# A change to a kernel

A Trainium2 kernel in raw Bass. Each change is traced through the code before it is run; then its result is given, and at the end why.

## The inputs

The reference program's inputs, by name, type and shape:

~~~text
x: float32 [4, 256, 256]
ctx_2048: float32 [4, 1601, 256]
mask_BxSx4224_bf0: bool [4, 256, 528]
L0_attn_w_qkv: float32 [768, 256]
L0_attn_w_out: float32 [256, 256]
L0_xattn_wq: float32 [256, 256]
L0_xattn_wk: float32 [256, 256]
L0_xattn_wv: float32 [256, 256]
L0_xattn_wo: float32 [256, 256]
L0_ffn_w_gate: float32 [1024, 256]
L0_ffn_w_up: float32 [1024, 256]
L0_ffn_w_down: float32 [256, 1024]
L1_attn_Wq: float32 [256, 2048]
L1_attn_Wkvc: float32 [256, 64]
L1_attn_Wkdec: float32 [64, 512]
L1_attn_Wvdec: float32 [64, 512]
L1_attn_Wqrope: float32 [256, 1024]
L1_attn_Wkrope: float32 [64, 256]
L1_attn_Wo: float32 [3072, 256]
L1_xattn_Wq: float32 [256, 256]
L1_xattn_Wg: float32 [256, 256]
L1_xattn_bg: float32 [256]
L1_xattn_Wkv: float32 [512, 256]
L1_xattn_Wo: float32 [256, 256]
L1_ffn_w_gate: float32 [256, 8]
L1_ffn_w1: float32 [8, 256, 512]
L1_ffn_w3: float32 [8, 256, 512]
L1_ffn_w2: float32 [8, 512, 256]
~~~

## The kernel

This version passes the check below. Parts that the changes do not touch are left out, as marked.

~~~python
import numpy as np
import concourse.bass as bass
from concourse import mybir
from contextlib import ExitStack
F32 = mybir.dt.float32
F32R = mybir.dt.float32r
BF16 = mybir.dt.bfloat16
U32 = mybir.dt.uint32
I32 = mybir.dt.int32
ACT = mybir.ActivationFunctionType
ALU = mybir.AluOpType
AX = mybir.AxisListType.X
P = 128
B, S, E = 4, 256, 256
KT = E // P
TPB = S // P
NT = B * TPB
LN_EPS = 1e-5
H0, D0, WIN = 16, 16, 64
FILLS = 8
D0P = 32
# ... lines 22 to 33 stand in the diff
Q_EPS = 1e-5
MAGIC = 1.5 * 2.0 ** 23
H1, KV1, HD, RD, LAT = 16, 4, 128, 64, 64
RH = RD // 2
SC1 = float(HD + RD) ** -0.5
PAIRS = H1 // 2
Z_EPS = 1e-6
DX = 16
HT = P // DX
NE, TOPK, FI = 8, 2, 512
CAP = 30.0
FM = FI // P
TOKENS = B * S
TILES = TOKENS * TOPK // P + NE - 1
# ... lines 48 to 52 left out
LO, HI = 0, 1
KBANKS = (4, 5, 0, 1)
# ... lines 55 to 76 left out
def build(nc, d, xs, ys, out):
    with ExitStack() as ctx:
# ... lines 79 to 85 left out
        class Region:
            def __init__(self, base, words):
                self.base, self.words = base, words
# ... lines 89 to 91 left out
            def cut(self, *shape, dt=F32):
                n = int(np.prod(shape))
                words = -(-n // 2) if dt == BF16 else n
                assert self.at + words <= self.words, (self.at, words, self.words)
                v = arena[:, self.base + self.at:self.base + self.at + words]
                self.at += words
                if dt != F32:
                    v = v.bitcast(dt)
                names = " ".join("abcd"[:len(shape)])
                if len(shape) == 1:
                    return v
                return v.rearrange(f"p ({names}) -> p {names}", **dict(zip("abcd", shape)))
        PS = [ctx.enter_context(nc.psum_tensor(f"bank{i}", [P, 512], F32)) for i in range(8)]
# ... lines 105 to 141 left out
        arena = sb("arena", [P, N2 + N1 + N3])
        U2, U1, U3 = Region(0, N2), Region(N2, N1), Region(N2 + N1, N3)
        ctxT, ctxR = [None, None], [None, None]
        for n in (LO, HI):
            U1.start(n * SLOT)
            ctxT[n] = U1.cut(KT, CTX)
            ctxR[n] = U1.cut(CB, E + 2)
# ... lines 149 to 158 left out
        w_qr = U1.cut(KT, H1, RD)
        w_rot = U1.cut(H1, RH)
        w_f32 = U2.cut(3, 2 * FF)
        U2.start(0)
        w_oh = U2.cut(H1, E)
        qT = U3.cut(2, KT, S)
        kmask = U3.cut(2, KT, 8, S)
        sm = U3.cut(4, 4, P)
        PT = U3.cut(4, 4, P)
        U3.start(0)
        pair = lambda *shape: [U3.cut(*shape), U3.cut(*shape)]
        xq = pair(KT, S)
        xk = pair(KT, S)
        xv = pair(TPB, E)
# ... lines 173 to 181 stand in the diff
        fq = U3.cut(NT, E, dt=BF16)
        U3.start(ek_at)
        m1 = U3.cut(KT, E + 2)
        U3.start(kf_at)
        m1T = U3.cut(KT, E)
        U3.start(2560)
        fqT = U3.cut(2, KT, S, dt=BF16)
        sg = U3.cut(2, 512)
        hh = U3.cut(2, FF)
        hr = U3.cut(FF)
        hq = U3.cut(2, FF, dt=BF16)
        hqT = U3.cut(2, FF // P, P, dt=BF16)
        U3.start(0)
        cT = U3.cut(S)
        cR = U3.cut(2, TPB, LAT)
        kg = U3.cut(2, KV1, S)
        qe = U3.cut(3, 2, S)
        dp = U3.cut(6, 3, P)
        dpT = U3.cut(4, 3 * P)
        doT = U3.cut(PAIRS, S)
# ... lines 202 to 255 left out
        names = """ld_const ld_x ld_xrow ld_attn0 ld_x0 ld_x1 ld_ctxT ld_ctxR ld_ffn ld_lat ld_cbias ld_wq ld_wo ld_out
            const_set ln_var ln_rstd ln_done xT_raw xT_done
            a_q a_k0 a_k1v0 a_v12 a_q_sb a_k0_sb a_k1_sb a_v_sb a_s a_max a_exp a_rinv a_norm
            a_pt a_pt_even a_pt_odd a_o a_o_sb a_y ld_rest ld_wo0
            b_q b_k b_v b_hi b_lo c_Thi c_Tlo c_Rhi c_Rlo wk_split b_s b_max b_exp b_t b_pt_hi b_pt b_o b_o_sb b_ot b_ot_sb b_y
            x_k x_exp x_kf x_kf_hi x_kf_lo x_m1 x_m1_sb x_m1T x_m1T_sb x_kv x_kvbd
            w_abs w_sum w_scale w_round w_tern
            f_sc f_fac f_round f_q f_qT f_qT_sb f_gu f_sig f_h f_hsc f_hround f_hq f_hqT f_hqT_sb f_y
# ... lines 264 to 269 left out
            dve_step pool_step""".split()
        G = {n: sem(n) for n in names}
        y_got = ("y_got01", "y_got23", "y_got45", "y_got67")
        def r32(a):
            if a.dtype == F32R:
                return a
            at = a.offset
            if a.tensor.name == w_x1.name:
                t, rows = w_x1_split, 5 * KT * E
            else:
                at -= N2
                t, rows = U1_split, N1
                if at % (N2 + N1 + N3) >= N1:
                    t, rows, at = U3_split, N3, at - N1
            assert at < rows
            return bass.AP(t, at, [[rows, a.ap[0][1]]] + list(a.ap[1:]))
# ... lines 286 to 288 left out
        def _(sp):
            def load(dst, src, s):
                sp.dma_start(dst, src).then_inc(G[s], 16)
# ... lines 292 to 299 left out
            def load_ctxT(b):
                load(ctxT[LO], d["ctxT"][b], "ld_ctxT")
            def load_ctxR(b):
                src = d["ctx"][b]
                load(ctxR[LO][:, 0:CB - 1, 0:E], src[0:(CB - 1) * P, :].rearrange("(t p) e -> p t e", p=P), "ld_ctxR")
                load(ctxR[LO][0:CLAST, CB - 1, 0:E], src[(CB - 1) * P:CTX, :], "ld_ctxR")
# ... lines 306 to 308 left out
                load(w_x1[:, n, :, :], d[f"w_x1_{n}"], "ld_x1")
            load(bg[:, :], d["bg"], "ld_x1")
            for n in range(3):
                load(w_f32[:, n, :], d[f"w_f{n}"], "ld_ffn")
            sp.wait_ge(G["const_set"], 6)
            xs_tiles = xs.rearrange("(t p) e -> p t e", p=P)
            for at in range(0, ROWS // P, NT):
                n = min(NT, ROWS // P - at)
                load(xs_tiles[:, at:at + n, :], zeros.unsqueeze(1).broadcast_to([P, n, E]), "ld_zero")
            load(w_kvc[:, :, :], d["w_kvc"], "ld_lat")
            load(w_ki[:, :, 0:LAT], d["eye4"], "ld_lat")
            load(w_kr[:, :, :], d["w_kr"], "ld_lat")
            load(w_kd[:, :, :], d["w_kd"], "ld_lat")
            load(w_vd[:, :, :], d["w_vd"], "ld_lat")
# ... lines 323 to 332 stand in the diff
            sp.wait_ge(G["b_o"], 2 * B)
            load(w_qT, d["w_qT"], "ld_wq")
            load(w_qr, d["w_qr"], "ld_wq")
            for n in range(NE):
                if n == 0:
                    sp.wait_ge(G["d_w"], NT)
                if (n + 1) * EXP_W > N2 >= n * EXP_W:
                    sp.wait_ge(G["d_y"], B)
                    sp.wait_ge(G["d_o"], B * PAIRS)
                load(w_all[:, n, :], d["w_exp"][:, n, :], "ld_exp")
            def load_rows(i, slot):
                row = sp.value_load(table[0:1, 1, bass.ds(i, 1)], min_val=0, max_val=ROWS - P)
                sp.dma_start(xg[:, slot, :], xs[bass.ds(row, P), :]).then_inc(G[f"m_x{slot}"], 16)
            def store_rows(i, slot):
                sp.wait_ge(G["m_y_sb"], i + 1)
                sp.dma_start(ys[bass.ds(i * P, P), :], yt[:, slot, :]).then_inc(G[f"m_st{slot}"], 16)
            def m_step(i, slot, first=False, last=False):
                if not last:
                    sp.wait_ge(G["m_xT"], i + 1)
# ... lines 352 to 354 left out
            sp.wait_ge(G["r_table"], 2)
            sp.wait_ge(G["r_scat"], 16 * TOPK * NT)
# ... lines 357 to 361 left out
            with sp.Fori(1, TILES // 2 - 1) as h:
# ... lines 363 to 367 left out
            sp.wait_ge(G["m_st0"], 16 * (TILES // 2 + 1))
            sp.wait_ge(G["m_st1"], 16 * (TILES // 2))
            for t in range(NT):
                sp.wait_ge(G["ln_done"], 5 * NT + t + 1)
                sp.dma_start(out[t * P:(t + 1) * P, :], x_row[:, t, :]).then_inc(G["ld_out"], 16)
            sp.wait_ge(G["ld_out"], 16 * NT)
        @block.gpsimd
        def _(pool):
# ... lines 376 to 381 left out
            g.tensor_scalar(r32(ctxR[LO][:, :, E:E + 2]), ones[:, 0:2 * CB].rearrange("p (t c) -> p t c", t=CB), 0.0, None, ALU.mult).then_inc(G["const_set"], 1)
# ... lines 383 to 388 left out
            def rstd_of(n):
                s = n % 4
                pool.wait_ge(G["ln_var"], n + 1)
                g.tensor_scalar(rstd[:, s:s + 1], mv[:, s, 1:2], LN_EPS, None, ALU.add).then_inc(G["pool_step"], 1)
                steps[0] += 1
                pool.wait_ge(G["pool_step"], steps[0])
                g.tensor_tensor(rstd[:, s:s + 1], rstd[:, s:s + 1], mhalf[:, :], ALU.pow).then_inc(G["ln_rstd"], 1)
            for n in range(FILLS * B + 8):
                b, i = divmod(n, FILLS)
                if n < FILLS * B:
                    pool.wait_ge(G["a_rinv"], n + 1)
                    g.tensor_tensor(sm[:, n % 4, :, :], sm[:, n % 4, :, :],
                                    rinv[:, n % 8, :].unsqueeze(2).broadcast_to([P, 4, P]), ALU.mult).then_inc(G["a_norm"], 1)
                if i == 5 and b > 0:
                    for t in range(TPB):
                        rstd_of(2 * (b - 1) + t)
            pool.wait_ge(G["a_y"], B)
            pool.wait_ge(G["ld_zero"], 16 * (NE + 1))
            g.tensor_scalar(r32(ctxR[HI][:, :, E:E + 2]), ones[:, 0:2 * CB].rearrange("p (t c) -> p t c", t=CB), 1.0, None, ALU.mult).then_inc(G["const_set"], 1)
# ... lines 408 to 416 stand in the diff
                cos = cst[0:parts, C_COS:C_COS + heads * RH].rearrange("p (h r) -> p h r", h=heads)
                sin = cst[0:parts, C_SIN:C_SIN + heads * RH].rearrange("p (h r) -> p h r", h=heads)
                x1, x2 = src[:, :, 0:RH], src[:, :, RH:RD]
                o1, o2 = dst[:, :, 0:RH], dst[:, :, RH:RD]
                t = w_rot[0:parts, 0:heads, :]
                o, a1, b1, op = ((o1, x1, x2, ALU.subtract), (o2, x2, x1, ALU.add))[half]
                for dst1, p0, p1, f in ((o, a1, cos, ALU.mult), (t, b1, sin, ALU.mult), (o, o, t, op)):
                    g.tensor_tensor(dst1, p0, p1, f).then_inc(G["d_rot"], 1)
                    rots[0] += 1
                    pool.wait_ge(G["d_rot"], rots[0])
            rots = [0]
            pool.wait_ge(G["ld_lat"], 96)
            pool.wait_ge(G["ld_wq"], 32)
            for n in range(NT):
                if n < 2:
                    rotate(w_ki[:, :, LAT:P], w_kr[:, :, :], LAT, KV1, n)
                elif n < 2 + 2 * KT:
# ... lines 434 to 436 left out
            def norm_p(p):
                for h in (2 * p, 2 * p + 1):
                    pool.wait_ge(G["d_rinv"], h + 1)
                    for j, (a, z) in enumerate(((0, 1), (1, 3))):
# ... lines 441 to 464 left out
            for t in range(NT):
                for c, o in enumerate((y_lo, y_hi)):
# ... lines 467 to 471 left out
        def _(act):
            a = nc.scalar
            act.wait_ge(G["const_set"], 8)
            def xT_copy(stage, b):
                n = stage * B + b
                act.wait_ge(G["xT_raw"], n + 1)
                a.activation(xT[:, :, b * S:(b + 1) * S], PS_xT[stage][:, :].rearrange("p (k t) -> p k t", k=KT),
                             ACT.Copy).then_inc(G["xT_done"], 1)
# ... lines 480 to 499 left out
            for n in range(FILLS * B + 8):
                b, i = divmod(n, FILLS)
                if i == 0 and 0 < b < B:
                    a_keys1(b, 1)
                if n < FILLS * B:
# ... lines 505 to 507 left out
                    for h in range(4):
                        a.activation(sm[:, n % 4, h, :], PS[n % 3][:, h * P:(h + 1) * P], ACT.Exp, bias=mx[:, n % 8, h:h + 1],
                                     accum_out=rsum[:, n % 8, h:h + 1]).then_inc(G["a_exp"], 1)
                if 3 <= n < FILLS * B + 3 and n % 2 == 0:
                    act.wait_ge(G["a_pt"], n - 2)
                    a.activation(PT[:, (n - 3) % 4, :, :], PS[4][:, :].rearrange("p (h q) -> p h q", h=4),
                                 ACT.Copy).then_inc(G["a_pt_odd"], 1)
# ... lines 515 to 528 left out
            def hi(out, src, s, **k):
                a.activation(r32(out), src, ACT.Copy, **k).then_inc(G[s], 1)
            def c_split(b):
                act.wait_ge(G["ld_ctxT"], 16 * (b + 1))
                for lo, z in TCOLS:
                    hi(ctxT[HI][:, :, lo:z], ctxT[LO][:, :, lo:z], "c_Thi")
            def c_split_rows(c):
                lo, z = RBLOCKS[c]
                full = min(z, CB - 1)
                hi(ctxR[HI][:, lo:full, 0:E], ctxR[LO][:, lo:full, 0:E], "c_Rhi")
                if z == CB:
                    hi(ctxR[HI][0:CLAST, CB - 1, 0:E], ctxR[LO][0:CLAST, CB - 1, 0:E], "c_Rhi")
            def b_exp(u):
                act.wait_ge(G["b_max"], u + 1)
                for c, (lo, z) in enumerate(SCOLS):
                    a.activation(prob[:, lo:z], PS[c][:, 0:z - lo], ACT.Exp, bias=bmx[:, 4:5],
                                 accum_out=bsum[:, c:c + 1]).then_inc(G["b_exp"], 1)
            def b_probT(u, c):
                nb = 4 if c < 3 else 3
                act.wait_ge(G["b_t"], 4 * u + c + 1)
                hi(probT[HI][:, 4 * c:4 * c + nb, :], PS[4 + c % 2][:, 0:nb * P].rearrange("p (j q) -> p j q", j=nb), "b_pt_hi")
            def b_oT(u):
                act.wait_ge(G["b_ot"], u + 1)
                a.activation(xoT, PS[7 if u % 2 else 6][:, 0:KT * P].rearrange("p (k t) -> p k t", k=KT),
                             ACT.Copy).then_inc(G["b_ot_sb"], 1)
            def f_round(t):
                act.wait_ge(G["f_sc"], t + 1)
                if t > 0:
                    act.wait_ge(G["f_q"], t)
# ... lines 558 to 569 stand in the diff
            def b_split_qk(b):
                act.wait_ge(G["b_q"], b + 1)
                hi(xq[HI], PS[0][:, :].rearrange("p (k t) -> p k t", k=KT), "b_hi", scale=float(E) ** -0.5)
                act.wait_ge(G["b_k"], b + 1)
                hi(xk[HI], PS[1][:, :].rearrange("p (k t) -> p k t", k=KT), "b_hi")
            def b_split_v(b):
                act.wait_ge(G["b_v"], b + 1)
                hi(xv[HI], PS[2][:, :].rearrange("p (t e) -> p t e", t=TPB), "b_hi")
            b_split_qk(0)
            b_split_v(0)
            for b in range(B):
# ... lines 581 to 600 stand in the diff
                a.activation(m1T, PS[6][:, :].rearrange("p (k t) -> p k t", k=KT), ACT.Copy).then_inc(G["x_m1T_sb"], 1)
                b_exp(2 * b + 1)
                if b + 1 < B:
                    b_split_qk(b + 1)
                for c in range(4):
                    b_probT(2 * b + 1, c)
                if b + 1 < B:
                    c_split(b + 1)
                b_oT(2 * b)
                if b + 1 < B:
                    b_split_v(b + 1)
                if b < 3:
                    act.wait_ge(G["w_scale"], b + 1)
                    a.activation(w_f32[:, b, :], w_f32[:, b, :], ACT.Identity, scale=wsi[:, b:b + 1],
# ... lines 615 to 646 left out
            for t in range(NT + 1):
# ... lines 648 to 657 left out
                if t == 1:
                    f_round(NT - 2)
                    f_round(NT - 1)
# ... lines 661 to 672 left out
            for p in range(NP + 4):
# ... lines 674 to 679 left out
                if p < NP:
                    for h in (2 * p, 2 * p + 1):
                        for j, (lo, hi) in enumerate(((0, 1), (1, 3))):
                            if j == 0:
                                act.wait_ge(G["d_max"], 2 * h + 2)
                            a.activation(dp[:, h % 6, lo:hi, :],
                                         PS[2 + h % 2][:, lo * P:hi * P].rearrange("p (c k) -> p c k", k=P), ACT.Exp,
# ... lines 687 to 701 left out
            def e_exp(b):
                act.wait_ge(G["e_q"], b + 1)
                a.activation(eq[:, b % 2, :], PS[4 + b % 2][:, :], ACT.Exp).then_inc(G["e_exp"], 1)
# ... lines 705 to 708 left out
            def r_exp(b):
                act.wait_ge(G["r_v"], b + 1)
                a.activation(rt[:, 2 * b:2 * b + 2, :], rt2[:, 2 * b:2 * b + 2, :], ACT.Exp, scale=CAP).then_inc(G["r_exp"], 1)
# ... lines 712 to 753 left out
        def _(dve):
            v = nc.vector
            steps = [0]
            def link(ins):
                ins.then_inc(G["dve_step"], 1)
                steps[0] += 1
                dve.wait_ge(G["dve_step"], steps[0])
            def ln_begin(n, add):
                s = n % 4
                link(add(res[:, s, :]))
                link(v.bn_stats(stats[:, s, :], res[:, s, :]))
                v.bn_aggr(mv[:, s, :], stats[:, s, :]).then_inc(G["ln_var"], 1)
            def ln_end(n):
                s, t = n % 4, n % NT
                dve.wait_ge(G["ln_rstd"], n + 1)
                v.tensor_scalar(x_row[:, t, :], res[:, s, :], mv[:, s, 0:1], rstd[:, s:s + 1], ALU.subtract,
                                ALU.mult).then_inc(G["ln_done"], 1)
            def add_rows(bank, at, t):
                return lambda o: v.tensor_tensor(o, PS[bank][:, at:at + E], x_row[:, t, :], ALU.add)
# ... lines 773 to 779 left out
            for n in range(FILLS * B + 8):
                b, i = divmod(n, FILLS)
                if n < FILLS * B:
# ... lines 783 to 785 left out
                if 1 <= n <= FILLS * B:
                    dve.wait_ge(G["a_exp"], 4 * n)
                    v.reciprocal(rinv[:, (n - 1) % 8, :], rsum[:, (n - 1) % 8, :]).then_inc(G["a_rinv"], 1)
                if 3 <= n < FILLS * B + 3 and n % 2:
# ... lines 790 to 802 left out
            def lo(out, src, high, s):
                v.tensor_tensor(r32(out), src, r32(high).bitcast(F32), ALU.subtract).then_inc(G[s], 1)
            def c_split(b):
                for c, (at, z) in enumerate(TCOLS):
                    dve.wait_ge(G["c_Thi"], 4 * b + c + 1)
                    lo(ctxT[LO][:, :, at:z], ctxT[LO][:, :, at:z], ctxT[HI][:, :, at:z], "c_Tlo")
            def c_split_rows(b, c):
                at, z = RBLOCKS[c]
                full = min(z, CB - 1)
                dve.wait_ge(G["c_Rhi"], NR * b + c + 1)
                lo(ctxR[LO][:, at:full, 0:E], ctxR[LO][:, at:full, 0:E], ctxR[HI][:, at:full, 0:E], "c_Rlo")
                if z == CB:
                    dve.wait_ge(G["c_Rhi"], NR * (b + 1))
                    lo(ctxR[LO][0:CLAST, CB - 1, 0:E], ctxR[LO][0:CLAST, CB - 1, 0:E], ctxR[HI][0:CLAST, CB - 1, 0:E], "c_Rlo")
            def b_max(u):
                for c, (at, z) in enumerate(SCOLS):
# ... lines 819 to 826 left out
            def b_probT(u, c):
                nb = 4 if c < 3 else 3
                dve.wait_ge(G["b_pt_hi"], 4 * u + c + 1)
                lo(probT[LO][:, 4 * c:4 * c + nb, :], PS[4 + c % 2][:, 0:nb * P].rearrange("p (j q) -> p j q", j=nb),
                   probT[HI][:, 4 * c:4 * c + nb, :], "b_pt")
            def b_rinv(u):
                dve.wait_ge(G["b_exp"], 4 * u + 4)
                link(v.tensor_reduce(bsum[:, 4:5], bsum[:, 0:4], AX, ALU.add))
# ... lines 835 to 838 left out
            def f_scales(t):
                j = t
                dve.wait_ge(G["ln_done"], NT + t + 1)
                link(v.tensor_reduce(fs[:, j, 0:1], x_row[:, t, :], AX, ALU.max, apply_absolute_value=True))
                link(v.tensor_scalar(fs[:, j, 1:2], fs[:, j, 0:1], Q_EPS, 1.0 / QMAX, ALU.max, ALU.mult))
                v.reciprocal(fs[:, j, 2:3], fs[:, j, 1:2]).then_inc(G["f_sc"], 1)
            def f_quant(t):
                dve.wait_ge(G["f_round"], t + 1)
                v.tensor_scalar(fq[:, t, :], fr, MAGIC, QMAX, ALU.subtract, ALU.min).then_inc(G["f_q"], 1)
# ... lines 848 to 858 left out
            def b_split_qk(b):
                dve.wait_ge(G["b_hi"], 3 * b + 1)
                v.scalar_tensor_tensor(out=r32(xq[LO]), in0=PS[0][:, :].rearrange("p (k t) -> p k t", k=KT), scalar=float(E) ** -0.5,
                                       in1=r32(xq[HI]).bitcast(F32), op0=ALU.mult, op1=ALU.subtract).then_inc(G["b_lo"], 1)
                dve.wait_ge(G["b_hi"], 3 * b + 2)
                lo(xk[LO], PS[1][:, :].rearrange("p (k t) -> p k t", k=KT), xk[HI], "b_lo")
            def b_split_v(b):
                dve.wait_ge(G["b_hi"], 3 * b + 3)
                lo(xv[LO], PS[2][:, :].rearrange("p (t e) -> p t e", t=TPB), xv[HI], "b_lo")
            def w_quant(n):
                dve.wait_ge(G["w_round"], n + 1)
                link(v.tensor_scalar(w_f32[:, n, :], w_f32[:, n, :], MAGIC, 1.0, ALU.subtract, ALU.min))
                v.tensor_scalar(w_ff[:, n, :], w_f32[:, n, :], -1.0, None, ALU.max).then_inc(G["w_tern"], 1)
            b_split_qk(0)
            b_split_v(0)
            for b in range(B):
                b_max(2 * b)
                if b > 0:
                    b_ln(2 * b - 1)
# ... lines 878 to 908 stand in the diff
                    v.tensor_scalar(kvd[:, b, k, P:P + HT], hmask, m1[:, k, E:E + 1], None, ALU.mult).then_inc(G["dve_step"], 1)
                    steps[0] += 1
                v.tensor_tensor(kvd[:, b, :, 0:P], PS[6][:, 0:KT * P].rearrange("p (k e) -> p k e", k=KT),
                                blk.unsqueeze(1).broadcast_to([P, KT, P]), ALU.mult).then_inc(G["x_kvbd"], 1)
                if b + 1 < B:
                    b_split_qk(b + 1)
                for c in range(4):
                    b_probT(2 * b + 1, c)
# ... lines 917 to 922 stand in the diff
                    b_split_v(b + 1)
                if b < 3:
                    dve.wait_ge(G["w_sum"], b + 1)
                    link(v.tensor_scalar(wsc[:, b:b + 1], PS[6][:, 0:1], 1.0 / (FF * E), Q_EPS, ALU.mult, ALU.add))
                    v.reciprocal(wsi[:, b:b + 1], wsc[:, b:b + 1]).then_inc(G["w_scale"], 1)
            f_factors(0, NT - TPB)
            b_ln(2 * B - 1)
            def f_hidden(t):
                j, i = t % 2, t
                for c in range(2):
                    dve.wait_ge(G["f_sig"], 2 * t + c + 1)
                    dve.wait_ge(G["f_gu"], 4 * t + 2 * c + 2)
                    v.tensor_tensor(hh[:, j, c * 512:(c + 1) * 512], sg[:, c, :], PS[2 + 2 * c][:, :], ALU.mult).then_inc(G["f_h"], 1)
# ... lines 936 to 942 left out
            def f_hidden_quant(t):
                j = t % 2
                dve.wait_ge(G["f_hround"], t + 1)
                v.tensor_scalar(hq[:, j, :], hr, MAGIC, QMAX, ALU.subtract, ALU.min).then_inc(G["f_hq"], 1)
            def f_out(t):
                n = 2 * NT + t
                dve.wait_ge(G["f_y"], t + 1)
                ln_begin(n, lambda o: v.scalar_tensor_tensor(out=o, in0=PS[6][:, 0:E], scalar=fh[:, t % 2, 4:5],
                                                             in1=x_row[:, t, :], op0=ALU.mult, op1=ALU.add))
            for t in range(NT + 1):
                if t < NT:
                    f_hidden(t)
                if t == 0:
                    for n in (NT - 2, NT - 1):
                        ln_end(NT + n)
                    for n in (NT - 2, NT - 1):
                        f_scales(n)
# ... lines 960 to 964 left out
                if t == 1:
                    f_quant(NT - 2)
                    f_quant(NT - 1)
# ... lines 968 to 1002 left out
            def pair_rows(o, at, s):
                link(v.tensor_reduce(shi[:, at], slots[:, at, :], AX, ALU.max))
                link(v.tensor_reduce(ssm[:, at], slots[:, at, :], AX, ALU.add))
                v.tensor_scalar(o[:, 1, at], shi[:, at], -1.0, None, ALU.add).then_inc(G[s], 1)
                v.scalar_tensor_tensor(out=o[:, 0, at], in0=ssm[:, at], scalar=-1.0, in1=shi[:, at],
                                       op0=ALU.add, op1=ALU.subtract).then_inc(G[s], 1)
            def r_top(b):
# ... lines 1010 to 1012 left out
                v.tensor_tensor(rt2[:, at, :], rt[:, at, :], each(rtop, at), ALU.subtract).then_inc(G["r_v"], 1)
            def each(x, at):
                return x[:, at].unsqueeze(2).broadcast_to([P, TPB, NE])
            def r_choose(b):
                at = slice(2 * b, 2 * b + 2)
                dve.wait_ge(G["r_exp"], b + 1)
                link(v.tensor_reduce(rsm[:, at], rt[:, at, :], AX, ALU.add))
# ... lines 1020 to 1026 left out
                link(v.tensor_tensor(rcmp, rcmp, rcm2, ALU.add))
                link(v.tensor_reduce(rt2[:, at, :], rcmp, AX, ALU.add))
# ... lines 1029 to 1031 left out
            def r_place(b):
# ... lines 1033 to 1035 left out
                link(v.tensor_tensor(slots[:, at, :], PS[7][:, TPB * NE:2 * TPB * NE].rearrange("p (t e) -> p t e", t=TPB),
                                     first, ALU.add))
                link(v.tensor_tensor(slots[:, at, :], slots[:, at, :], rt2[:, at, :], ALU.mult))
                pair_rows(tok_rows, at, "r_rows")
            def r_weights():
# ... lines 1041 to 1043 left out
                link(v.tensor_reduce(w_hi, chosen, AX, ALU.add))
                link(v.tensor_reduce(w_lo, wgt, AX, ALU.add))
                link(v.tensor_tensor(w_lo, w_lo, w_hi, ALU.subtract))
# ... lines 1047 to 1053 left out
            def e_features(b):
# ... lines 1055 to 1057 left out
                v.scalar_tensor_tensor(out=qf[:, s, :, :].rearrange("p k t -> p (k t)"), in0=PS[4 + s][:, :], scalar=0.0,
                                       in1=eq[:, s, :], op0=ALU.max, op1=ALU.add).then_inc(G["e_qf"], 1)
            def e_divide(b):
                dve.wait_ge(G["e_nd"], 2 * b + 2)
                parts = lambda t: PS[t][:, 0:KT * (P + HT)].rearrange("p (f c) -> p f c", f=KT)
                for t in range(TPB):
                    ins = v.tensor_scalar(eri[:, t, :].rearrange("p (f h) -> p f h", f=KT), parts(t)[:, :, P:P + HT],
                                          Z_EPS, None, ALU.add)
# ... lines 1066 to 1103 left out
            link(v.tensor_reduce(etiles, ecmp, AX, ALU.add))
            link(v.tensor_tensor(ecm2, tri, etiles.unsqueeze(1).broadcast_to([P, NE, NE]), ALU.mult))
            link(v.tensor_reduce(eends, ecm2, AX, ALU.add))
            link(v.tensor_tensor(eends, eends, etiles, ALU.add))
            link(v.tensor_scalar(eskip, etiles, -float(P), float(TOKENS), ALU.mult, ALU.add))
            link(v.tensor_tensor(tcmp, tile_no.unsqueeze(2).broadcast_to([P, TILES, NE]),
                                 eends.unsqueeze(1).broadcast_to([P, TILES, NE]), ALU.is_ge))
            link(v.tensor_reduce(tab[:, 0, :], tcmp, AX, ALU.add))
            link(v.tensor_tensor(tcmp, tcmp, eskip.unsqueeze(1).broadcast_to([P, TILES, NE]), ALU.mult))
            link(v.tensor_reduce(tab[:, 1, :], tcmp, AX, ALU.add))
            link(v.scalar_tensor_tensor(out=tab[:, 1, :], in0=tile_no, scalar=float(P), in1=tab[:, 1, :], op0=ALU.mult, op1=ALU.add))
# ... lines 1115 to 1117 left out
            link(v.tensor_tensor(eends, eends, etiles, ALU.subtract))
            link(v.tensor_scalar(eends, eends, float(P), 1.0, ALU.mult, ALU.add))
            link(v.tensor_tensor(eends, eends, cst[:, C_EROW:C_EROW + NE], ALU.subtract))
            link(v.tensor_tensor(slots, slots, eends.unsqueeze(1).broadcast_to([P, NT, NE]), ALU.add))
# ... lines 1122 to 1135 left out
            def add_experts(t):
                def add(o):
                    dve.wait_ge(G[y_got[t // 2]], 2 * 16 * TOPK)
                    link(v.scalar_tensor_tensor(out=o, in0=y_lo[:, t, :], scalar=w_lo[:, t:t + 1], in1=x_row[:, t, :],
                                                op0=ALU.mult, op1=ALU.add))
                    return v.scalar_tensor_tensor(out=o, in0=y_hi[:, t, :], scalar=w_hi[:, t:t + 1], in1=o,
                                                  op0=ALU.mult, op1=ALU.add)
                return add
# ... lines 1144 to 1149 left out
        def _(pe):
# ... lines 1151 to 1164 left out
            def a_query_key(b):
# ... lines 1166 to 1169 left out
                elif b > 1:
# ... lines 1171 to 1183 left out
            def a_scores(n):
                b, i = divmod(n, FILLS)
# ... lines 1186 to 1206 left out
            def a_transpose(n):
                pe.wait_ge(G["a_norm"], n + 1)
                if n >= 2:
                    pe.wait_ge(G["a_pt_odd" if n % 2 else "a_pt_even"], n // 2)
# ... lines 1211 to 1213 left out
            def a_output(n):
                b, i = divmod(n, FILLS)
                f, g, t = i // 4, (i // 2) % 2, i % 2
                pe.wait_ge(G["a_pt_odd" if n % 2 else "a_pt_even"], n // 2 + 1)
# ... lines 1218 to 1220 left out
                for h in range(4):
                    for w, lo, hi in ((0, 0, P),) if t == 0 else ((1, P, P + WIN), (2, P + WIN, S)):
                        head = (8 * f + 4 * g + h) * D0P
                        ins = mm(PS[7][h * D0P:(h + 1) * D0P, g * S + lo:g * S + hi], vpad[:, b % 2, w, head:head + D0P],
                                 PT[:, n % 4, h, lo - t * P:hi - t * P], tile_position=(0, h * D0P))
                if i % 4 == 3:
                    ins.then_inc(G["a_o"], 1)
            def a_project_out(b):
# ... lines 1229 to 1232 left out
                else:
                    pe.wait_ge(G["xT_done"], b)
# ... lines 1235 to 1243 left out
            for n in range(FILLS * B + 8):
                b, i = divmod(n, FILLS)
                if n < FILLS * B:
                    a_scores(n)
                if 3 <= n < FILLS * B + 3:
                    a_transpose(n - 3)
                if 5 <= n < FILLS * B + 5:
# ... lines 1251 to 1273 left out
            def split(o, w, x, start=True, stop=True):
                mm(o, r32(w[HI]), r32(x[HI]), start=start, stop=False)
                mm(o, r32(w[HI]), r32(x[LO]), start=False, stop=False)
                return mm(o, r32(w[LO]), r32(x[HI]), start=False, stop=stop)
            def b_project_qk(b):
                seq = lambda k: xT[:, k, b * S:(b + 1) * S]
                pe.wait_ge(G["xT_done"], b + 1)
                if b == 0:
                    pe.wait_ge(G["a_exp"], 4 * FILLS * B)
                for n, s in enumerate(("b_q", "b_k")):
                    if b > 0:
                        pe.wait_ge(G["b_exp"], 4 * (2 * b - 1) + n + 1)
# ... lines 1286 to 1288 left out
            def b_project_v(b):
                if b > 0:
                    pe.wait_ge(G["b_exp"], 4 * (2 * b - 1) + 3)
                for t in range(TPB):
                    ins = project(PS[2][:, t * E:(t + 1) * E], lambda k: xT[:, k, b * S + t * P:b * S + (t + 1) * P],
                                  lambda k: w_x0[:, 2, k, :])
                ins.then_inc(G["b_v"], 1)
            def b_score(u, c):
                b, t = divmod(u, TPB)
                lo, hi = CCOLS[c]
                if u == 0 and c == 3:
                    pe.wait_ge(G["a_pt_even"], FILLS * B // 2)
                if t == 0 and c < 3:
                    pe.wait_ge(G["b_lo"], 3 * b + c + 1)
                else:
# ... lines 1304 to 1310 stand in the diff
                for k in range(KT):
                    ins = split(PS[c][:, 0:hi - lo], q(k), part(ctxT, k, lo, hi), start=k == 0, stop=k == KT - 1)
                if c == 3:
                    for k in range(KT):
                        ins = split(PS[c][:, hi - lo:hi - lo + S], q(k), part(xk, k, 0, S), start=k == 0, stop=k == KT - 1)
                ins.then_inc(G["b_s"], 1)
            def b_transpose(u, c):
                if c == 0:
                    pe.wait_ge(G["b_exp"], 4 * u + 4)
# ... lines 1320 to 1326 stand in the diff
                    ins = mm(PS[4 + c % 2][0:hi - lo, j * P:(j + 1) * P], prob[:, lo:hi], ident, is_transpose=True)
                ins.then_inc(G["b_t"], 1)
            def key_block(n):
                if n < CB:
                    return n * P, min((n + 1) * P, CTX)
                return CTX + (n - CB) * P, CTX + (n - CB + 1) * P
            def b_values(u):
                b = u // TPB
                pe.wait_ge(G["b_pt"], 4 * u + 4)
                if u % 2:
                    pe.wait_ge(G["b_o_sb"], u)
                else:
                    pe.wait_ge(G["x_m1_sb"], 2 * b + 2)
                for n in range(CB + TPB):
                    at, z = key_block(n)
                    rows = z - at
                    x = [ctxR[i][0:rows, n, 0:E] if n < CB else xv[i][:, n - CB, :] for i in (LO, HI)]
                    ins = split(PS[7][:, 0:E], [probT[i][0:rows, n, :] for i in (LO, HI)], x, start=n == 0, stop=n == CB + TPB - 1)
                ins.then_inc(G["b_o"], 1)
            def b_outT(u):
                pe.wait_ge(G["b_o_sb"], u + 1)
                if u % 2 == 0:
                    pe.wait_ge(G["x_kvbd"], u // 2 + 1)
                for k in range(KT):
                    ins = mm(PS[7 if u % 2 else 6][:, k * P:(k + 1) * P], xo[:, k * P:(k + 1) * P], ident, is_transpose=True)
                ins.then_inc(G["b_ot"], 1)
            def b_project_out(u):
                pe.wait_ge(G["b_ot_sb"], u + 1)
                ins = project(PS[7 if u % 2 else 6][:, 0:E], lambda k: xoT[:, k, :], lambda k: w_x0[:, 3, k, :])
# ... lines 1356 to 1398 stand in the diff
                    for h in range(KT):
                        ins = mm(PS[6][:, k * S + h * P:k * S + (h + 1) * P], m1[:, h, k * P:(k + 1) * P], ident, is_transpose=True)
                ins.then_inc(G["x_m1T"], 1)
            def x_values(b):
                pe.wait_ge(G["x_m1T_sb"], b + 1)
                for h in range(KT):
                    ins = project(PS[6][:, h * P:(h + 1) * P], lambda k: m1T[:, k, h * P:(h + 1) * P],
                                  lambda k: w_x1[:, 1, k, h * P:(h + 1) * P])
                ins.then_inc(G["x_kv"], 1)
            def f_transpose(b):
                pe.wait_ge(G["f_q"], 2 * b + 2)
                if b == 0:
                    pe.wait_ge(G["b_exp"], 8 * NT // 2)
                else:
                    pe.wait_ge(*((G["f_qT_sb"], b) if b < 3 else (G["xT_done"], B + b - 2)))
# ... lines 1414 to 1497 left out
            def d_latent(b):
                seq = lambda k: xT[:, k, b * S:(b + 1) * S]
                pe.wait_ge(G["xT_done"], B + b + 1)
                if b == 0:
                    pe.wait_ge(G["d_w_sb"], 2 * PAIRS)
                elif b == 1:
# ... lines 1504 to 1531 left out
            def d_query(p):
                b, q = divmod(p, PAIRS)
                pe.wait_ge(G["xT_done"], B + b + 1)
                if p == 0:
                    pe.wait_ge(G["f_sig"], 2 * NT)
                elif p == 1:
                    pe.wait_ge(G["xT_done"], 2 * B)
# ... lines 1539 to 1549 left out
            pe.wait_ge(G["xT_done"], 2 * B - 1)
# ... lines 1551 to 1587 left out
            def d_out(b):
                pe.wait_ge(G["d_o_sb"], PAIRS * (b + 1))
                if b > 0:
                    pe.wait_ge(G["xT_done"], 2 * B + b)
# ... lines 1592 to 1619 left out
            def e_feature_rows(bank, b, n, s):
                pe.wait_ge(G["xT_done"], 2 * B + b + 1)
# ... lines 1622 to 1625 left out
            def e_gate(b):
                if b == 0:
                    pe.wait_ge(G["d_q_sb"], NP)
                elif b == 2:
# ... lines 1630 to 1654 left out
            def r_logits(b):
                pe.wait_ge(G["xT_done"], 3 * B + b + 1)
# ... lines 1657 to 1687 left out
            for b in range(B + 2):
# ... lines 1689 to 1694 left out
                if 1 <= b <= B:
                    pe.wait_ge(*((G["xT_done"], 3 * B + b - 1) if b > 1 else (G["d_o_sb"], NP)))
# ... lines 1697 to 1750 left out
def kernel(**inputs):
# ... lines 1752 to 1760 left out
    for n, k in enumerate("qkvo"):
        a[f"w_x0_{n}"] = pack(i[f"L0_xattn_w{k}"].T)
    a["ctx"] = i["ctx_2048"]
    a["ctxT"] = np.ascontiguousarray(i["ctx_2048"].transpose(0, 2, 1).reshape(B, KT, P, CTX).transpose(0, 2, 1, 3))
    wkv = i["L1_xattn_Wkv"]
    for n, w in enumerate((wkv[:E], wkv[E:], i["L1_xattn_Wq"], i["L1_xattn_Wg"], i["L1_xattn_Wo"])):
        a[f"w_x1_{n}"] = pack(w.T)
    a["bg"] = np.ascontiguousarray(i["L1_xattn_bg"].reshape(KT, P).T)
    for n, k in enumerate(("gate", "up", "down")):
# ... lines 1770 to 1790 left out
~~~

## The check

Each version is built for the chip and then run in the instruction-level simulator with its race detector on. The run must end, and the outputs must be finite and agree with the reference within bounds. A version can fail by a data race, a semaphore race, a deadlock, NaN or inf, wrong values, a read of memory that it has not written, or a refusal by the build. The simulator fills memory that was never written with NaN and refuses most reads of bytes that still belong to an earlier tile.

## Change 1, to the kernel above

~~~diff
--- before.py
+++ after.py
@@ -22,12 +22,13 @@
 CTX = 1601
 CB = -(-CTX // P)
 CLAST = CTX - (CB - 1) * P
+CP = -(-CB // 2)
 KEYS = CTX + S
 CCOLS = [(0, 512), (512, 1024), (1024, KEYS - 511), (KEYS - 512, CTX)]
 TCOLS = CCOLS[:3] + [(KEYS - 511, CTX)]
 SCOLS = CCOLS[:2] + [(1024, KEYS - 512), (KEYS - 512, KEYS)]
-RBLOCKS = [(0, 3), (3, 6), (6, 9), (9, CB)]
-RSTEPS = (0, 1, 4, 7)
+RBLOCKS = [(0, 4), (4, 8), (8, CB)]
+RSTEPS = (0, 1, 3)
 NR = len(RBLOCKS) + 1
 FF = 1024
 QMAX = 127.0
@@ -173,9 +174,9 @@
         prob = U3.cut(KEYS + 1)[:, 0:KEYS]
         probT = pair(CB + TPB, P)
         ek_at = U3.at
-        ek = U3.cut(4, E)
+        kf_lo = U3.cut(3, 2 * E)
         kf_at = U3.at
-        kf = pair(3, E)
+        kf_hi = U3.cut(2, 2 * E)
         xo = U3.cut(E)
         xoT = U3.cut(KT, P)
         fr = U3.cut(E)
@@ -323,10 +324,10 @@
             load(w_rt[:, :, :], d["w_rt"], "ld_lat")
             for b in range(1, B):
                 sp.wait_ge(G["b_s"], 4 * TPB * b)
-                sp.wait_ge(G["x_k"], CB * b)
+                sp.wait_ge(G["x_k"], CP * b)
                 load_ctxT(b)
                 sp.wait_ge(G["b_o"], TPB * b)
-                sp.wait_ge(G["x_m1"], CB * b)
+                sp.wait_ge(G["x_m1"], CP * b)
                 load_ctxR(b)
             sp.wait_ge(G["w_tern"], 3)
             load(w_oh, d["w_oh"], "ld_wo")
@@ -408,9 +409,11 @@
             for b in range(B):
                 if b > 0:
                     rstd_of(NT + 2 * b - 1)
-                for n in range(CB * b, CB * (b + 1)):
+                for n in range(CP * b, CP * (b + 1)):
+                    words = 2 * E if n % CP < CP - 1 else E
                     pool.wait_ge(G["x_kf_hi"], n + 1)
-                    g.tensor_tensor(r32(kf[LO][:, n % 3, :]), ek[:, n % 4, :], r32(kf[HI][:, n % 3, :]).bitcast(F32), ALU.subtract).then_inc(G["x_kf_lo"], 1)
+                    low, high = r32(kf_lo[:, n % 3, 0:words]), r32(kf_hi[:, n % 2, 0:words])
+                    g.tensor_tensor(low, kf_lo[:, n % 3, 0:words], high.bitcast(F32), ALU.subtract).then_inc(G["x_kf_lo"], 1)
                 rstd_of(NT + 2 * b)
             rstd_of(2 * NT - 1)
             def rotate(dst, src, parts, heads, half):
@@ -558,12 +561,12 @@
                 a.activation(fr, x_row[:, t, :], ACT.Identity, scale=fs[:, t, 2:3],
                              bias=magic[:, :]).then_inc(G["f_round"], 1)
             def x_exp(n):
-                t = n % CB
-                rows = P if t < CB - 1 else CLAST
+                c = n % CP
+                rows, words = (P, 2 * E) if c < CP - 1 else (CLAST, E)
                 act.wait_ge(G["x_k"], n + 1)
-                if n >= 4:
-                    act.wait_ge(G["x_kf_lo"], n - 3)
-                a.activation(ek[0:rows, n % 4, :], PS[KBANKS[t % 4]][0:rows, 0:E], ACT.Exp).then_inc(G["x_exp"], 1)
+                if n >= 3:
+                    act.wait_ge(G["x_m1"], n - 2)
+                a.activation(kf_lo[0:rows, n % 3, 0:words], PS[KBANKS[c % 4]][0:rows, 0:words], ACT.Exp).then_inc(G["x_exp"], 1)
             act.wait_ge(G["ld_x1"], 96)
             hi(wk_hi[:, :, :], w_x1[:, 0, :, :], "wk_split")
             c_split(0)
@@ -581,20 +584,21 @@
                 if b > 0:
                     b_oT(2 * b - 1)
                 b_exp(2 * b)
-                x_exp(CB * b)
+                x_exp(CP * b)
                 act.wait_ge(G["ld_ctxR"], 32 * (b + 1))
-                for t in range(CB):
-                    n = CB * b + t
-                    if t + 1 < CB:
+                for c in range(CP):
+                    n = CP * b + c
+                    words = 2 * E if c < CP - 1 else E
+                    if c in RSTEPS:
+                        c_split_rows(RSTEPS.index(c))
+                    if c + 1 < CP:
                         x_exp(n + 1)
-                    if t in RSTEPS:
-                        c_split_rows(RSTEPS.index(t))
                     act.wait_ge(G["x_kf"], n + 1)
-                    if n >= 3:
-                        act.wait_ge(G["x_m1"], n - 2)
-                    hi(kf[HI][:, n % 3, :], ek[:, n % 4, :], "x_kf_hi")
-                    if t in (8, 11) and b > 0:
-                        f_round(2 * b - (2 if t == 8 else 1))
+                    if n >= 2:
+                        act.wait_ge(G["x_m1"], n - 1)
+                    hi(kf_hi[:, n % 2, 0:words], kf_lo[:, n % 3, 0:words], "x_kf_hi")
+                    if c in (4, 6) and b > 0:
+                        f_round(2 * b - (2 if c == 4 else 1))
                 for c in range(4):
                     b_probT(2 * b, c)
                 act.wait_ge(G["x_m1T"], b + 1)
@@ -878,31 +882,30 @@
                 if b < 3:
                     v.tensor_reduce(wabs[:, b:b + 1], w_f32[:, b, :], AX, ALU.add,
                                     apply_absolute_value=True).then_inc(G["w_abs"], 1)
-                for t in range(CB):
-                    n = CB * b + t
-                    rows = P if t < CB - 1 else CLAST
+                for c in range(CP):
+                    n = CP * b + c
+                    rows, words = (P, 2 * E) if c < CP - 1 else (CLAST, E)
                     dve.wait_ge(G["x_exp"], n + 1)
-                    link(v.tensor_scalar(ek[0:rows, n % 4, :], ek[0:rows, n % 4, :], 1.0, None, ALU.min))
-                    v.scalar_tensor_tensor(out=ek[0:rows, n % 4, :], in0=PS[KBANKS[t % 4]][0:rows, 0:E], scalar=0.0,
-                                           in1=ek[0:rows, n % 4, :], op0=ALU.max, op1=ALU.add).then_inc(G["x_kf"], 1)
-                    if t in RSTEPS:
-                        c_split_rows(b, RSTEPS.index(t))
-                    if t == 4 and b > 0:
+                    k1 = kf_lo[0:rows, n % 3, 0:words]
+                    link(v.tensor_scalar(k1, k1, 1.0, None, ALU.min))
+                    v.scalar_tensor_tensor(out=k1, in0=PS[KBANKS[c % 4]][0:rows, 0:words], scalar=0.0,
+                                           in1=k1, op0=ALU.max, op1=ALU.add).then_inc(G["x_kf"], 1)
+                    if c in RSTEPS:
+                        c_split_rows(b, RSTEPS.index(c))
+                    if c == 2 and b > 0:
                         ln_end(NT + 2 * b - 2)
                         ln_end(NT + 2 * b - 1)
-                    if t in (5, 7) and b > 0:
-                        f_scales(2 * b - (2 if t == 5 else 1))
-                    if t in (9, 12) and b > 0:
-                        f_quant(2 * b - (2 if t == 9 else 1))
+                    if c in (3, 4) and b > 0:
+                        f_scales(2 * b - 5 + c)
+                    if c in (5, 6) and b > 0:
+                        f_quant(2 * b - 7 + c)
                 b_rinv(2 * b)
                 for c in range(4):
                     b_probT(2 * b, c)
-                dve.wait_ge(G["x_m1"], CB * (b + 1))
+                dve.wait_ge(G["x_m1"], CP * (b + 1))
                 for k in range(KT):
                     v.tensor_copy(m1[:, k, 0:E + 1], PS[6 + k][:, 0:E + 1]).then_inc(G["x_m1_sb"], 1)
                 b_max(2 * b + 1)
-                if b > 0:
-                    w_quant(b - 1)
                 b_out(2 * b)
                 dve.wait_ge(G["x_kv"], b + 1)
                 for k in range(KT):
@@ -917,6 +920,8 @@
                 b_rinv(2 * b + 1)
                 if b + 1 < B:
                     c_split(b + 1)
+                if b > 0:
+                    w_quant(b - 1)
                 b_out(2 * b + 1)
                 b_ln(2 * b)
                 if b + 1 < B:
@@ -1304,7 +1309,7 @@
                     if u > 0:
                         pe.wait_ge(G["b_exp"], 4 * (u - 1) + c + 1)
                     if t > 0 and c < 2:
-                        pe.wait_ge(G["x_kf"], CB * (b + 1))
+                        pe.wait_ge(G["x_kf"], CP * (b + 1))
                 pe.wait_ge(G["c_Tlo"], 4 * b + c + 1)
                 part = lambda x, k, a, z: [x[n][:, k, a:z] for n in (LO, HI)]
                 q = lambda k: part(xq, k, t * P, (t + 1) * P)
@@ -1320,7 +1325,7 @@
                 if c >= 2 or u % 2:
                     pe.wait_ge(G["b_pt"], 4 * u + c - 1)
                 else:
-                    pe.wait_ge(G["x_kf"], CB * (u // 2 + 1))
+                    pe.wait_ge(G["x_kf"], CP * (u // 2 + 1))
                 for j in range(4 if c < 3 else 3):
                     n = 4 * c + j
                     lo, hi = key_block(n)
@@ -1356,43 +1361,46 @@
                 ins.then_inc(G["b_y"], 1)
             def x_keys(b):
                 wk = lambda k: [w_x1[:, 0, k, :], wk_hi[:, k, :]]
-                def key_fill(t):
-                    rows = P if t < CB - 1 else CLAST
-                    if t < 2:
+                def key_fill(c):
+                    if c < 2:
                         if b > 0:
                             pe.wait_ge(G["b_pt"], 8 * b)
                         else:
-                            pe.wait_ge(*((G["xT_done"], B) if t else (G["a_pt_odd"], FILLS * B // 2)))
-                    elif t < 4:
-                        pe.wait_ge(G["b_exp"], 8 * b + t - 1)
+                            pe.wait_ge(*((G["xT_done"], B) if c else (G["a_pt_odd"], FILLS * B // 2)))
+                    elif c < 4:
+                        pe.wait_ge(G["b_exp"], 8 * b + c - 1)
                     else:
-                        pe.wait_ge(G["x_kf"], CB * b + t - 3)
-                    for k in range(KT):
-                        ins = split(PS[KBANKS[t % 4]][0:rows, 0:E], [ctxT[i][:, k, t * P:t * P + rows] for i in (LO, HI)], wk(k),
-                                    start=k == 0, stop=k == KT - 1)
+                        pe.wait_ge(G["x_kf"], CP * b + c - 3)
+                    for t in range(2 * c, min(2 * c + 2, CB)):
+                        rows = P if t < CB - 1 else CLAST
+                        for k in range(KT):
+                            ins = split(PS[KBANKS[c % 4]][0:rows, t % 2 * E:(t % 2 + 1) * E],
+                                        [ctxT[i][:, k, t * P:t * P + rows] for i in (LO, HI)], wk(k), start=k == 0, stop=k == KT - 1)
                     ins.then_inc(G["x_k"], 1)
-                for t in range(4):
-                    key_fill(t)
+                for c in range(4):
+                    key_fill(c)
                 if b == 0:
                     pe.wait_ge(G["a_v_sb"], 3 * B)
                 else:
                     pe.wait_ge(G["w_scale"], b)
                 pe.wait_ge(G["ln_var"], NT + 2 * b)
-                for t in range(CB):
-                    rows = P if t < CB - 1 else CLAST
-                    n = CB * b + t
-                    for c, (at, z) in enumerate(RBLOCKS):
-                        if t == at:
-                            pe.wait_ge(G["c_Rlo"], NR * b + c + 1)
-                    if t == CB - 1:
+                for c in range(CP):
+                    n = CP * b + c
+                    for i, (at, z) in enumerate(RBLOCKS):
+                        if 2 * c == at:
+                            pe.wait_ge(G["c_Rlo"], NR * b + i + 1)
+                    if c == CP - 1:
                         pe.wait_ge(G["c_Rlo"], NR * (b + 1))
                     pe.wait_ge(G["x_kf_lo"], n + 1)
-                    for h in range(KT):
-                        ins = split(PS[6 + h][:, 0:E + 2], [kf[i][0:rows, n % 3, h * P:(h + 1) * P] for i in (LO, HI)],
-                                    [ctxR[i][0:rows, t, :] for i in (LO, HI)], start=t == 0, stop=t == CB - 1)
+                    for t in range(2 * c, min(2 * c + 2, CB)):
+                        rows = P if t < CB - 1 else CLAST
+                        for h in range(KT):
+                            at = t % 2 * E + h * P
+                            ins = split(PS[6 + h][:, 0:E + 2], [kf_lo[0:rows, n % 3, at:at + P], kf_hi[0:rows, n % 2, at:at + P]],
+                                        [ctxR[i][0:rows, t, :] for i in (LO, HI)], start=t == 0, stop=t == CB - 1)
                     ins.then_inc(G["x_m1"], 1)
-                    if t + 4 < CB:
-                        key_fill(t + 4)
+                    if c + 4 < CP:
+                        key_fill(c + 4)
             def x_transpose(b):
                 pe.wait_ge(G["x_m1_sb"], 2 * b + 2)
                 for k in range(KT):
~~~

### Trace

1. The diff in order:
   - Constants: CP = 7 (CTX = 1601, CB = 13, CLAST = 65); RBLOCKS becomes three blocks, RSTEPS (0,1,3), NR = 4.
   - U3: `ek` and the `kf` pair become `kf_lo` (3 slots of 512) and `kf_hi` (2 slots of 512).
   - SP: thresholds on x_k and x_m1 use CP.
   - Pool: the subtraction runs in place in `kf_lo`.
   - ACT: x_exp, the row splits, hi into `kf_hi`, and f_round at c = 4, 6.
   - DVE: the chunk loop, ln_end, f_scales and f_quant move; w_quant moves later.
   - PE: x_kf thresholds, key_fill over full banks KBANKS (4,5,0,1), m1 products into banks 6 and 7.

2. Space and aliases. Old: 1024 + 1536 = 2560 words. New: 1536 + 1024 = 2560, so `xo` and everything after it stay in place. `m1` (516 words at ek_at) now lies over kf_lo slot 0 and four words of slot 1; `m1T` (512 words at kf_at) is exactly kf_hi slot 0.

3. Can `m1` overwrite live kf_lo? DVE copies after `dve.wait_ge(G["x_m1"], CP * (b + 1))`, when all seven chunks are consumed. Its readers are x_transpose on PE and the kvd ops on DVE. The next x_exp(7(b+1)) follows ACT's b_exp(2b+2), which needs b_max(2b+2), issued by DVE after it waited on `x_kv` and, through later links and waits, after the kvd ops. `m1T` is written on ACT after x_m1T, hence after all m1 products. The next hi into slot 0 needs an x_kf that DVE issues only after x_kv. Both aliases are ordered.

4. First use over phase A. xq, xk, xv take 3072 words, prob 1858, probT 3840, putting kf_lo at 8770..10306 and kf_hi at 10306..11330. That covers the tail of kmask, sm (9216..11264) and the start of PT. x_exp(0) waits x_k >= 1, from PE work issued after its phase A transposes and outputs. The Trainium skill's TensorE page states that matmuls complete in program order, so those reads are over. Pool's norm writes to sm precede a_transpose through a_norm. Ordered.

5. Ring of kf_lo. x_exp(n) writes slot n%3 after `act.wait_ge(G["x_m1"], n - 2)`, so chunks 0..n-3 are consumed. n=3 waits 1 and reuses slot 0; n=10 waits 8 and reuses chunk 7's slot; n=27 waits 25, chunk 24's slot. Then x_exp → DVE min (linked) and add → x_kf → ACT hi → x_kf_hi → Pool subtract → x_kf_lo → PE. Each stage has its wait. For kf_hi, `act.wait_ge(G["x_m1"], n - 1)` covers chunk n-2; n=2 waits 1. Pool read that slot before PE could proceed.

6. Unwritten partitions at the tail? For c=6, x_exp and DVE touch 65 rows and 256 words, while hi and Pool take all 128 partitions over 256 words. n=6 uses slot 0, filled fully by n=3; n=13 slot 1 by n=10; n=20 slot 2 by n=17; n=27 slot 0 by n=24. The stale rows are finite, and PE reads only 0:65. Their previous writer, Pool, is ordered by the x_m1 wait. No NaN there.

7. Two start groups now share a key bank. For c=0, t=0 writes columns 0:256 and stops before t=1 starts on 256:512. The PSUM page of the Trainium skill says first_mm clears bits over the bank and leaves data. The even group is already complete, so its values survive. Output per matmul is 256 words, inside the bank. x_k rises once, after both halves. For c=6 only t=12 runs and only 0:E is read.

8. Bank reuse at full width. c=0 and 1 wait b_pt 8b, which covers both readers of banks 4 and 5; at b=0 they wait a_pt_odd 16 and xT_done 4. c=2 waits b_exp 8b+1 (bank 0), c=3 waits 8b+2 (bank 1). Fills 4, 5, 6 wait x_kf 7b+1, +2, +3, the last reads of banks 4, 5, 0 by chunks 0, 1, 2. Afterwards b_score(2b+1) at c<2 and b_transpose(2b) at c<2 wait x_kf 7(b+1). No engine pair meets in a bank.

9. Does the pipeline stall? ACT at c issues x_exp(n+1), needing x_k n+2 and x_m1 n-1. Chunk n-2's hi is already issued, so PE can reach that count. x_exp(4) needs fill 4, issued after PE's chunk 0, which needs x_kf_lo 1 from hi(0). x_exp(6) needs fill 6 after chunk 2, whose hi ran earlier. No cycle.

10. Row splits. ACT raises c_Rhi by one for each of blocks 0 and 1, and by two for block 2, giving 4 = NR. DVE waits 4b+1, +2, +3, +4. PE waits c_Rlo 4b+1 at c=0, 4b+2 at c=2 (tiles 4,5), 4b+3 at c=4 (tiles 8,9), 4(b+1) at c=6. ACT splits block 2 at c=3 before x_exp(4), and DVE at c=3 needs only x_exp(3) first. Both sides advance. Reloading ctxR waits x_m1 7b and b_o 2b, covering every reader.

11. Quantisation. At b=1, DVE does ln_end 8+0 and 8+1 at c=2, f_scales(0) at c=3, f_scales(1) at c=4 (2b-5+c). ACT does f_round(0) at c=4, and f_round(1) at c=6 after f_q 1. DVE does f_quant(0) at c=5 and f_quant(1) at c=6 (2b-7+c). DVE's c=6 add precedes f_quant(1), so ACT's last hi gets x_kf 14; its x_m1 wait of 12 needs PE chunk 4 of the batch, whose row block is split at c=3. At b=3 the indices are 4 and 5. Pool's rstd_of for the odd tile precedes its chunk loop. No cycle.

12. w_quant(b-1) moves after c_split(b+1). It waits w_round b, issued by ACT one batch earlier, and still reaches w_tern 3 at b=3 before SP loads w_oh. Python step numbering follows emission order. The placement of w_ff is not printed, nor are lines 848-858; nothing shown makes the later write unsafe.

13. Legality. r32 yields [rows, words] with contiguous columns; `split` receives [kf_lo, kf_hi], matching LO=0 and HI=1; matmul operands are last written through r32. Pool touches SBUF only. The DVE add has one PSUM input. Shapes agree at 512 and 256 words, and `at` spans 0..511.

14. Every traced place closes. The riskiest access is x_exp writing straight into the ring that PE reads, closed by `act.wait_ge(G["x_m1"], n - 2)`; next is the doubled key bank, closed by sequential groups and x_kf. The forecast is a pass, with residual doubt in unprinted lines.

Verdict before the run: it passes the check (chance of passing: 87 in 100).

### Result

The version read memory that it had not written, or went out of bounds.

~~~text
RuntimeError: Attempt to read data for sbuf tensor arena (id: 38) accessed memory that's potentially conflicting with
  - U3_split (line 84, 
~~~

## Trying a fix

The message, cut after `(line 84, `, rejects a read through `arena` (id 38) of bytes conflicting with `U3_split`; line 84 stands beside `U3_split` and is left out. The likely rule is that bytes last written through one name may not be read through the other. At chunk 3 Pool's in-place subtraction writes all 128 partitions of `kf_lo` slot 0 through `r32`. Chunk 6 reuses slot 0, but `x_exp` and DVE rewrite only 65 rows through `arena`; `hi` then reads all 128 rows through `arena`, so rows 65 to 127 still belong to `U3_split`. The in-place Pool line set this off: `ek` was never written through `r32`. Step 6 saw the stale rows but checked only NaN and order. Both `hi` and Pool's `kf_lo` input must stop at the written rows; PE already does.

~~~diff
--- before.py
+++ after.py
@@ -411,8 +411,8 @@
                     rstd_of(NT + 2 * b - 1)
                 for n in range(CP * b, CP * (b + 1)):
-                    words = 2 * E if n % CP < CP - 1 else E
+                    rows, words = (P, 2 * E) if n % CP < CP - 1 else (CLAST, E)
                     pool.wait_ge(G["x_kf_hi"], n + 1)
-                    low, high = r32(kf_lo[:, n % 3, 0:words]), r32(kf_hi[:, n % 2, 0:words])
-                    g.tensor_tensor(low, kf_lo[:, n % 3, 0:words], high.bitcast(F32), ALU.subtract).then_inc(G["x_kf_lo"], 1)
+                    low, high = r32(kf_lo[0:rows, n % 3, 0:words]), r32(kf_hi[0:rows, n % 2, 0:words])
+                    g.tensor_tensor(low, kf_lo[0:rows, n % 3, 0:words], high.bitcast(F32), ALU.subtract).then_inc(G["x_kf_lo"], 1)
                 rstd_of(NT + 2 * b)
             rstd_of(2 * NT - 1)
@@ -589,5 +589,5 @@
                 for c in range(CP):
                     n = CP * b + c
-                    words = 2 * E if c < CP - 1 else E
+                    rows, words = (P, 2 * E) if c < CP - 1 else (CLAST, E)
                     if c in RSTEPS:
                         c_split_rows(RSTEPS.index(c))
@@ -597,5 +597,5 @@
                     if n >= 2:
                         act.wait_ge(G["x_m1"], n - 1)
-                    hi(kf_hi[:, n % 2, 0:words], kf_lo[:, n % 3, 0:words], "x_kf_hi")
+                    hi(kf_hi[0:rows, n % 2, 0:words], kf_lo[0:rows, n % 3, 0:words], "x_kf_hi")
                     if c in (4, 6) and b > 0:
                         f_round(2 * b - (2 if c == 4 else 1))
~~~

For chunks 6, 13, 20 and 27, `hi` and Pool now touch exactly the 65 rows and 256 words that `x_exp` and DVE wrote through `arena`, and PE reads those same rows through `r32`, which takes its partition count from the slice. No semaphore count or space total changes. The remaining risks are a 65-partition Pool operand and a second fault, hidden behind this early stop, in the batch aliases or in lines left out. A pass is likely. Chance of passing: 86 in 100.

The patched version passed the check.

The run confirms that narrowing ACT's `hi` and Pool's subtraction to the written rows ends the refusal and that no further fault follows; the patched version was not run on a chip. It cures the fault: the reads of rows left from an earlier chunk are gone, no wait is added and the in-place ring stays. Both narrowings went in together, so neither is proven alone.

## Why change 1 failed

The deciding rule comes from the message and the check: bytes belong to the name that last wrote them, and finite values do not change that. In the passing kernel, of `ek` and `kf` only `kf` went through `r32`, so the rows of `ek` that the last chunk leaves unwritten kept one name.

By the code a chip would not be harmed (not run): `act.wait_ge(G["x_m1"], n - 2)` orders the earlier write, and PE reads only `0:rows`.

The trace in hindsight. Step 14's "Every traced place closes" is false, and so is its forecast of a pass, because step 6 stopped short. Step 6 had the exact place and even the previous writer, Pool, but it rested on "The stale rows are finite, and PE reads only 0:65" and tested only for NaN and order. It assumed that bytes once written may be read under any name, although the check also refuses a read of bytes that still belong to an earlier tile.

The printed code showed the mismatch: `return bass.AP(t, at, ...)` with `t` set to `U3_split`, Pool's output inside `r32(...)`, and `hi` applying `r32` to `out` only.

Step 13 looked at `r32` for PE's operands and never asked which name the ACT and Pool reads of `kf_lo` used. Step 5 followed the ring's order correctly, but did not follow the name through the in-place subtraction. The figures of steps 2, 4 and 5 stand.

To carry over. When a change lets one buffer be written through two names, check that all bytes a read takes were last written under the reader's own name, above all where a partial last chunk leaves older rows in place, even if the stale values are finite and unused.
